# A change to a kernel

A Trainium2 kernel in raw Bass. Each change is traced through the code before it is run; then its result is given, and at the end why.

## The reference

~~~python
import numpy as np
import jax
import jax.numpy as jnp
def _softmax(x, axis=-1):
    return jax.nn.softmax(x, axis=axis)
def _gelu(x):
    return jax.nn.gelu(x, approximate=True)
def _silu(x):
    return jax.nn.silu(x)
def _sigmoid(x):
    return jax.nn.sigmoid(x)
def _layernorm(x, axis=-1, eps=1e-05):
    m = jnp.mean(x, axis=axis, keepdims=True)
    v = jnp.var(x, axis=axis, keepdims=True)
    return (x - m) / jnp.sqrt(v + eps)
def _scatter_add(tgt, idx, src, axis=0):
    return tgt.at[idx].add(src)
def _segment_sum(src, seg, n):
    return jax.ops.segment_sum(src, seg, n)
kernel_name = 'mk_rec_standalone_d1_rec_r8_61f274'
def setup_inputs(seed: int=0):
    np.random.seed(seed)
    _w = jnp.asarray
    def _rec_inputs():
        import jax
        import jax.numpy as jnp
        _rk = jax.random.key(seed)
        r_x_emb = -0.000849101 + 1.0004 * jax.random.normal(jax.random.fold_in(_rk, 1), (512, 39, 16), jnp.float32)
        return r_x_emb
    r_x_emb = _rec_inputs()
    def _L0_rec_setup():
        import jax, jax.numpy as jnp
        import numpy as np
        NUM_FIELD = 39
        CIN_SIZE = [128, 128]
        EMBED_DIM = 16
        BATCH = 256
        key = jax.random.key(seed)
        k1, k2, k3 = jax.random.split(key, 3)
        x_emb = jax.random.normal(k1, (BATCH, NUM_FIELD, EMBED_DIM), dtype=jnp.float32)
        W0 = jax.random.normal(k2, (CIN_SIZE[0], NUM_FIELD * NUM_FIELD), dtype=jnp.float32) * 0.02
        W1 = jax.random.normal(k3, (CIN_SIZE[1], CIN_SIZE[0] * NUM_FIELD), dtype=jnp.float32) * 0.02
        return {'x_emb': x_emb, 'W0': W0, 'W1': W1}
    _L0_rec_all = _L0_rec_setup()
    _L0_rec_in = {k: v for k, v in _L0_rec_all.items() if k in ('W0', 'W1')}
    del _L0_rec_all
    return {'r_x_emb': r_x_emb, 'L0_rec_W0': _L0_rec_in['W0'], 'L0_rec_W1': _L0_rec_in['W1']}
def reference(r_x_emb, L0_rec_W0, L0_rec_W1):
    import jax
    import jax.numpy as jnp
    def _L0_rec_ref(x_emb, W0, W1):
        import jax, jax.numpy as jnp
        import numpy as np
        NUM_FIELD = 39
        CIN_SIZE = [128, 128]
        EMBED_DIM = 16
        BATCH = 256
        B, F, D = x_emb.shape
        x = x_emb
        outs = []
        for W in (W0, W1):
            last = x.shape[1]
            inter = (x[:, :, None, :] * x_emb[:, None, :, :]).reshape(B, last * F, D)
            x = jnp.einsum('bid,hi->bhd', inter, W)
            outs.append(x.sum(axis=-1))
        return jnp.concatenate(outs, axis=-1)
    y = _L0_rec_ref(r_x_emb, L0_rec_W0, L0_rec_W1)
    return y
_drawn_inputs = setup_inputs
def setup_inputs(seed=0):
    import zlib
    import numpy as np
    out = dict(_drawn_inputs(seed))
    spreads = {}
    factors = {}
    for name, (base, spread) in spreads.items():
        noise = np.random.default_rng([zlib.crc32(name.encode()), seed]).standard_normal(out[name].shape)
        drawn = base * np.exp(spread * noise) if base else spread * noise
        out[name] = jnp.asarray(drawn.astype(out[name].dtype))
    for name, factor in factors.items():
        out[name] = (out[name] * factor).astype(out[name].dtype)
    return out
~~~

## The kernel

This version passes the check below. Lines that stand in the diff are not repeated here, as marked.

~~~python
from contextlib import ExitStack
import concourse.bass as bass
import numpy as np
from concourse import mybir
F32 = mybir.dt.float32
F32R = mybir.dt.float32r
ALU = mybir.AluOpType
ACT = mybir.ActivationFunctionType
P = 128
B = 512
F = 39
D = 16
H = 128
COLS = B * D
CW = 512
CHUNKS = COLS // CW
GROUP = P // D
GROUPS = CW // P
FO = F + 1
GW = GROUP * FO
FULL = 6
# ... lines 22 to 29 stand in the diff
SQUARE_ROWS = (0, 32, 64, 96)
def plan_pairs():
    room = {i: FULL * ROW_FIELD.count(i) for i in range(F)}
    owned = {i: [] for i in range(F)}
    def place(pair, seen):
        for i in sorted(set(pair), key=lambda i: len(owned[i]) - room[i]):
            if i in seen:
                continue
            seen.add(i)
            if len(owned[i]) < room[i]:
                owned[i].append(pair)
                return True
            for other in list(owned[i]):
                if other[0] != other[1] and place(other, seen):
                    owned[i].remove(other)
                    owned[i].append(pair)
                    return True
        return False
    for i in range(F):
        for j in range(i + 1, F):
            assert place((i, j), set())
    squares = [i for i in range(F) if not place((i, i), set())]
    assert len(squares) == F * (F + 1) // 2 - FULL * P
    pairs = []
# ... lines 54 to 60 stand in the diff
            return ctx.enter_context(nc.sbuf_tensor(name, shape, dt))
        def ps(name, shape):
# ... lines 63 to 87 stand in the diff
        x1t_low = sb("x1t_low", [P, CW], F32R)
        xg_in = sb("xg_in", [P, 2, GROUPS, F])
        xg = sb("xg", [P, 2, 2, GROUPS, F], F32R)
        blocks = sb("blocks", [P, 2, 2, GROUPS, GW], F32R)
        sums = sb("sums", [P, 2, HALF])
        placed = [ps(f"placed{k}", [P, 2 * CW]) for k in range(2)]
# ... lines 94 to 110 stand in the diff
        xg_high_done = sem("xg_high_done")
        xg_low_done = sem("xg_low_done")
        blocks_loaded = [sem(f"blocks_loaded{k}") for k in range(2)]
        placed_done = sem("placed_done")
        z_done = sem("z_done")
        squares_done = sem("squares_done")
        high_done = sem("high_done")
        low_a_done = sem("low_a_done")
# ... lines 119 to 124 stand in the diff
        p_done = sem("p_done")
        p_high_done = sem("p_high_done")
        p_low_done = sem("p_low_done")
        out_done = sem("out_done")
# ... lines 129 to 142 stand in the diff
            return isinstance(m, int) and (m, k) == (MIDDLE, 1)
        def last_two(m, k):
            last = ((m, 0) if k == 1 else (m - 1, 1)) if seen(m, k) >= 1 else None
# ... lines 146 to 173 stand in the diff
                if seen(m, k) >= 2:
                    sp.wait_ge(p_done, GROUPS * (c - 1))
                for b in range(GROUP):
                    rows = slice(D * b, D * b + D)
                    sp.dma_start(blocks[rows, k, :, :, FO * b:FO * b + F].bitcast(F32),
                                 xg[rows, k].bitcast(F32)).then_inc(blocks_loaded[k], 16)
            def store(h):
                sp.wait_ge(x1_sums, h + 1)
                sp.dma_start(out[0:H, h * HALF:(h + 1) * HALF], sums[:, 0, :]).then_inc(stored, 16)
# ... lines 183 to 202 stand in the diff
                chunk(m, 1)
            chunk(MIDDLE, 0)
            chunk(MIDDLE, 1)
            store(0)
            chunk(END - 2, 0)
# ... lines 208 to 215 stand in the diff
        def _(pool):
            def split_x(m, k):
                pool.wait_ge(x_high_done, 2 * m + k + 1)
                lower = x_split[64:P, k, :]
                pool.tensor_tensor(lower, x_in[64:P, slot(2 * m + k)], lower.bitcast(F32), ALU.subtract)\
                    .then_inc(x_low_done, 1)
            def split_xg(m, k):
                c = 2 * m + k
                pool.wait_ge(xg_high_done, c + 1)
                if seen(m, k) >= 2:
                    pool.wait_ge(blocks_loaded[k], 16 * GROUP * m)
                pool.tensor_tensor(xg[:, k, 1], xg_in[:, k], xg[:, k, 0].bitcast(F32), ALU.subtract)\
                    .then_inc(xg_low_done, 1)
# ... lines 229 to 238 stand in the diff
                pool.wait_ge(x_low_done, min(c + 2, CHUNKS) if isinstance(c, int) else c + 2)
                low(m, k, 1)
                split_xg(m, k)
                low(m, k, 2)
                pool.wait_ge(high_done, STEPS * c + STEPS)
                pool.wait_ge(low_b_done, STEPS * c + STEPS - 1)
                lower = z_high[64:P, TILES - 1, :]
                pool.tensor_tensor(lower, squares[64:P, :], lower.bitcast(F32), ALU.subtract)\
                    .then_inc(low_b_done, 1)
                if more:
                    pool.wait_ge(low_b_done, STEPS * c + STEPS)
                    low(*following(m, k), 0)
                if split_next:
                    pool.wait_ge(low_b_done, STEPS * c + STEPS + 1)
                    split_x(m + 1, k)
            pool.memset(blocks[:, :, :, :, :].bitcast(F32), 0.0).then_inc(blocks_zero, 1)
            low(0, 0, 0)
            pool.wait_ge(blocks_zero, 1)
            pool.wait_ge(low_b_done, 1)
            pool.wait_ge(x_low_done, 1)
            split_x(0, 1)
            chunk(0, 0)
            chunk(0, 1)
            with pool.Fori(1, END) as m:
                chunk(m, 0)
                chunk(m, 1)
            chunk(END, 0, split_next=False)
            chunk(END, 1, split_next=False, more=False)
        @block.scalar
        def _(act):
            def split_x(m, k):
# ... lines 270 to 276 stand in the diff
                act.wait_ge(xg_loaded[k], 16 * (m + 1))
                if seen(m, k) >= 2:
                    act.wait_ge(blocks_loaded[k], 16 * GROUP * m)
                act.activation(xg[:, k, 0], xg_in[:, k], ACT.Copy).then_inc(xg_high_done, 1)
# ... lines 281 to 327 stand in the diff
                if before:
                    p_to_high(*before, 2)
                high(m, k, 2)
                if before:
                    p_to_high(*before, 3)
# ... lines 333 to 340 stand in the diff
                    out_to_sbuf(0)
                    act.wait_ge(x1_sums, 1)
# ... lines 343 to 349 stand in the diff
                        high(*then, 0)
                    if split_next:
                        split_x(m + 1, k)
                if last:
# ... lines 354 to 369 stand in the diff
                           ACT.Copy).then_inc(blocks_ones, 1)
# ... lines 371 to 378 stand in the diff
                chunk(m, 0)
                chunk(m, 1)
            chunk(END, 0, split_next=False)
# ... lines 382 to 388 stand in the diff
        @block.vector
# ... lines 390 to 438 stand in the diff
                    p_to_low(*before, 2)
                if before:
                    p_to_low(*before, 3)
# ... lines 442 to 449 stand in the diff
                    sum_x1(0)
                if last:
                    p_to_low(*last, 0)
                if more:
                    product(*then, 1)
# ... lines 455 to 484 stand in the diff
                chunk(m, 0)
                chunk(m, 1)
# ... lines 487 to 494 stand in the diff
        @block.tensor
# ... lines 496 to 512 stand in the diff
                if s == 0 and seen(m, k) >= 2:
# ... lines 514 to 519 stand in the diff
                    pe.wait_ge(low_a_done, 3 * c + s + 1)
                    for t in (2 * s, 2 * s + 1):
                        pe.matmul(acc, w0_high[:, t, :], z_high[:, t, :], start=(t == 0), stop=False)
                        pe.matmul(acc, w0_high[:, t, :], z_low[:, t, :], start=False, stop=False)
# ... lines 524 to 535 stand in the diff
                    pe.wait_ge(turned_low, c + 1)
                    pe.wait_ge(blocks_loaded[k], 16 * GROUP * (m + 1))
                if acc is None:
                    acc = p_acc[g % 2][:, 0:GW]
                    if g >= 2 or seen(m, k) >= 1:
                        pe.wait_ge(p_low_done, GROUPS * c + g - 1)
                rows = slice(g * P, (g + 1) * P)
                x_high, x_low = (blocks[:, k, n, g, :] for n in range(2))
                pe.matmul(acc, x1t_high[:, rows], x_high, start=True, stop=False)
# ... lines 545 to 564 stand in the diff
                    if middle(m, k) and s == 2:
                        pe.wait_ge(out_copied, 1)
                    if s == 0 and before:
                        group(*before, GROUPS - 1)
                    if s == 0 and last:
# ... lines 570 to 580 stand in the diff
                chunk(m, 0)
                chunk(m, 1)
            chunk(MIDDLE, 0)
            chunk(MIDDLE, 1)
            with pe.Fori(MIDDLE + 1, END) as m:
                chunk(m, 0)
                chunk(m, 1)
# ... lines 588 to 595 stand in the diff
            layer1(1)
def kernel(r_x_emb, L0_rec_W0, L0_rec_W1):
    import concourse.bacc as bacc
# ... lines 599 to 630 stand in the diff
    nc = bacc.Bacc("TRN2", target_bir_lowering=False, num_devices=1)
    args = [nc.dram_tensor(name, a.shape, F32, kind="ExternalInput").ap() for name, a in ins.items()]
    out = nc.dram_tensor("out_t", (2 * H, B), F32, kind="ExternalOutput").ap()
    build(nc, *args, out)
    r = run_bass_kernel_spmd(nc, [ins], core_ids=[0])
    return np.ascontiguousarray(r.results[0]["out_t"].T)
~~~

## The check

Each version is built for the chip and then run in the instruction-level simulator with its race detector on. The run must end, and the outputs must be finite and agree with the reference within bounds. A version can fail by a data race, a semaphore race, a deadlock, NaN or inf, wrong values, a read of memory that it has not written, or a refusal by the build. The simulator fills memory that was never written with NaN and refuses most reads of bytes that still belong to an earlier tile. The race detector takes semaphore waits and drains, with what follows from them, as order. Queue order serves between TensorE's matmuls and transposes, except in the row-tile case below; on another engine it does not order a compute instruction's write after an earlier compute instruction's read, whatever the distance. It also counts as data races, when nothing orders them, two engines on one PSUM bank and 32-partition quadrant, reads included; two matmuls from different row tiles of one tiling mode into one bank and quadrant; and two Pool instructions in which different Q7 cores both read or both write the same 16 partitions, the cores being counted from each operand's start partition. A wait on an engine's compute instruction covers its earlier compute instructions. Most reads of SBUF or PSUM bytes last written under another tensor's name are refused, padding included.

## Change 1, to the kernel above

~~~diff
--- before.py
+++ after.py
@@ -22,8 +22,11 @@
 TILES = FULL + 1
 STEPS = TILES // 2 + 1
 HALF = B // 2
-PARTS = 3
-PJ = F // PARTS
+SENT = 2
+PUTS = STEPS - 1
+HC = CHUNKS // 2
+CB = B // CHUNKS
+WARM = 3
 XS = 3
 ROW_FIELD = (list(range(F)) + list(range(64 - F)) + list(range(F)) + list(range(64 - F, F)))
 ROW_FIELD += list(range(P - len(ROW_FIELD)))
@@ -54,7 +57,7 @@
     for i in ROW_FIELD:
         pairs.append([(i, sum(pair) - i) for pair in (owned[i].pop() for _ in range(FULL))])
     return pairs, squares
-def build(nc, x_rows, x_groups, placing, identity, owner, w0_ij, w0_ji, w1, out):
+def build(nc, x_rows, x_sent, x_groups, placing, identity, owner, w0, w1, out):
     ctx = ExitStack()
     with ctx:
         def sb(name, shape, dt=F32):
@@ -63,25 +66,27 @@
             return ctx.enter_context(nc.psum_tensor(name, shape, F32))
         def sem(name):
             return ctx.enter_context(nc.semaphore(name))
-        with nc.sbuf_tensor("landed", [P, (3 * TILES + F) * H], F32) as landed:
-            placing_in = landed[:, 0:TILES * H].rearrange("p (t n) -> p t n", n=H)
-            w0_in = landed[:, TILES * H:2 * TILES * H].rearrange("p (t n) -> p t n", n=H)
-            w0_ji_in = landed[:, 2 * TILES * H:3 * TILES * H].rearrange("p (t n) -> p t n", n=H)
-            w1_in = landed[:, 3 * TILES * H:].rearrange("p (j n) -> p j n", n=H)
-        p_high = sb("p_high", [P, FO, HALF], F32R)
-        p_low = sb("p_low", [P, FO, HALF], F32R)
+        with nc.sbuf_tensor("landed", [P, 2 * HC * FO * CB], F32) as landed:
+            place_in = landed[:, 2 * TILES * H:(3 * TILES - SENT) * H].rearrange("p (t n) -> p t n", n=H)
+            w0_in = landed[:, 0:2 * TILES * H].rearrange("p (a t n) -> p a t n", a=2, n=H)
+            w1_in = landed[:, (HC + HC // 2) * FO * CB:(HC + HC // 2) * FO * CB + F * H]\
+                .rearrange("p (j n) -> p j n", n=H)
+        p_high = sb("p_high", [P, HC, FO, CB], F32R)
+        p_low = sb("p_low", [P, HC, FO, CB], F32R)
         w0_high = sb("w0_high", [P, TILES, H], F32R)
         w0_low = sb("w0_low", [P, FULL, H], F32R)
         w1_high = sb("w1_high", [P, F, H], F32R)
         w1_low = sb("w1_low", [P, F, H], F32R)
-        place = sb("place", [P, TILES, P], F32R)
+        place = sb("place", [P, TILES - SENT, P], F32R)
         ident = sb("ident", [P, P])
         ones8 = sb("ones8", [P, GROUP])
         x_in = sb("x_in", [P, XS * CW])
+        x_j = sb("x_j", [P, 2, SENT * CW])
         x_split = sb("x_split", [P, 2, CW], F32R)
-        z = sb("z", [P, 2, 2 * CW])
         squares = sb("squares", [P, CW])
         z_high = sb("z_high", [P, TILES, CW], F32R)
+        with nc.sbuf_tensor("z", [P, FULL, CW], F32) as z:
+            pass
         z_low = sb("z_low", [P, FULL, CW], F32R)
         x1 = sb("x1", [P, CW])
         x1t_high = sb("x1t_high", [P, CW], F32R)
@@ -94,17 +99,23 @@
         x1_acc = [ps(f"x1_acc{k}", [P, CW]) for k in range(2)]
         turned = x1_acc
         p_acc = [ps(f"p_acc{k}", [P, CW]) for k in range(2)]
-        out_acc = p_acc[1][:, 0:HALF]
-        constants_in = [sem(f"constants_in{k}") for k in range(3)]
-        w0_loaded = sem("w0_loaded")
-        w1_loaded = [sem(f"w1_loaded{n}") for n in range(PARTS)]
+        out_acc = [p_acc[1][:, 0:HALF], x1_acc[1][:, 0:HALF]]
+        last_turned = [x1_acc[0][:, 0:CW // 2], placed[0][:, CW:CW + CW // 2]]
+        last_acc = [a[:, 0:GW] for a in (*p_acc, *placed)]
+        zeros_ready = sem("zeros_ready")
+        place_loaded = sem("place_loaded")
+        place_ready = sem("place_ready")
+        ident_loaded = sem("ident_loaded")
+        ones_loaded = sem("ones_loaded")
+        w0_loaded = [sem(f"w0_loaded{n}") for n in range(2)]
+        w1_loaded = sem("w1_loaded")
+        w0_summed = sem("w0_summed")
         weights_high = sem("weights_high")
         weights_low = sem("weights_low")
-        w0_summed = sem("w0_summed")
-        place_ready = sem("place_ready")
         blocks_zero = sem("blocks_zero")
         blocks_ones = sem("blocks_ones")
         x_loaded = [sem(f"x_loaded{k}") for k in range(2)]
+        x_j_loaded = [sem(f"x_j_loaded{k}") for k in range(2)]
         xg_loaded = [sem(f"xg_loaded{k}") for k in range(2)]
         x_high_done = sem("x_high_done")
         x_low_done = sem("x_low_done")
@@ -119,6 +130,7 @@
         low_b_done = sem("low_b_done")
         step_done = sem("step_done")
         x1_out = sem("x1_out")
+        last_x1_out = sem("last_x1_out")
         x1_turned = sem("x1_turned")
         turned_high = sem("turned_high")
         turned_low = sem("turned_low")
@@ -129,14 +141,19 @@
         out_copied = sem("out_copied")
         x1_sums = sem("x1_sums")
         stored = sem("stored")
-        W0_DONE = 3
-        W1_DONE = W0_DONE + PARTS
+        W0_DONE = 4
+        W1_DONE = W0_DONE + HC - 2
         MIDDLE, END = CHUNKS // 4, CHUNKS // 2 - 1
         block = ctx.enter_context(nc.Block())
         def slot(c):
             return bass.ds((c % XS) * CW, CW)
-        def batch(c, g):
-            return bass.ds((c % (CHUNKS // 2)) * (GROUPS * GROUP) + g * GROUP, GROUP)
+        def p_of(p, c, g):
+            return p[:, bass.ds(c % HC, 1), :, g * GROUP:(g + 1) * GROUP].squeeze(1)
+        def w1_part(m, k):
+            first = (F + 2) // 6
+            return bass.ds((m - 1) * (F // 3) + k * first, F // 3 - first if k else first)
+        def put_count(c, s):
+            return PUTS * c + {2: 1, 1: 2, 3: 3}[s]
         def seen(m, k):
             return min(2 * m + k, 2) if isinstance(m, int) else 2
         def middle(m, k):
@@ -146,28 +163,32 @@
             return last, (m - 1, k) if seen(m, k) >= 2 else None
         def following(m, k):
             return (m, 1) if k == 0 else (m + 1, 0)
-        last_acc = [a[:, 0:GW] for a in (*p_acc, *placed)]
         @block.sync
         def _(sp):
             def load_x(c, k):
                 sp.dma_start(x_in[:, slot(c)], x_rows[:, bass.ds(c * CW, CW)]).then_inc(x_loaded[k], 16)
+            def load_x_j(c, k):
+                sp.dma_start(x_j[:, k, :], x_sent[:, c * SENT * CW:(c + 1) * SENT * CW]).then_inc(x_j_loaded[k], 16)
             def load_xg(c, k):
                 sp.dma_start(xg_in[:, k], x_groups[:, bass.ds(c * GROUPS, GROUPS), :])\
                     .then_inc(xg_loaded[k], 16)
-            def chunk(m, k, load_ahead=True, load_g=True):
-                c = 2 * m + k
+            def chunk(m, k, load_ahead=True, load_next=True):
+                c = 2 * m + k
+                sent_at, to, at = (c + 2) * SENT * CW, (c + XS) % XS * CW, (c + XS) * CW
+                if not isinstance(m, int):
+                    sent_at, to, at = sp.snap(sent_at), sp.snap(to), sp.snap(at)
+                if load_next:
+                    sp.wait_ge(z_done, 3 * c + 1)
+                    sp.dma_start(x_j[:, k, :], x_sent[:, bass.ds(sent_at, SENT * CW)])\
+                        .then_inc(x_j_loaded[k], 16)
                 if load_ahead:
-                    to, at = (c + XS) % XS * CW, (c + XS) * CW
-                    if not isinstance(m, int):
-                        to, at = sp.snap(to), sp.snap(at)
-                    sp.wait_ge(x_low_done, c + 1)
                     sp.wait_ge(z_done, 3 * c + 3)
                     sp.wait_ge(x_loaded[1 - k], 16 * (m + 1 + k))
                     sp.dma_start(x_in[:, bass.ds(to, CW)], x_rows[:, bass.ds(at, CW)])\
                         .then_inc(x_loaded[1 - k], 16)
                 sp.wait_ge(xg_high_done, c + 1)
                 sp.wait_ge(xg_low_done, c + 1)
-                if load_g:
+                if load_next:
                     load_xg(c + 2, k)
                 if seen(m, k) == 0:
                     sp.wait_ge(blocks_ones, 1)
@@ -183,20 +204,20 @@
                 sp.wait_ge(out_copied, h + 1)
                 sp.dma_start(out[H:2 * H, h * HALF:(h + 1) * HALF], sums[:, 1, :]).then_inc(stored, 16)
             load_x(0, 0)
-            sp.dma_start(placing_in, placing[:, :, :]).then_inc(constants_in[0], 16)
-            sp.dma_start(w0_in, w0_ij[:, :, :]).then_inc(w0_loaded, 16)
-            sp.dma_start(w0_ji_in, w0_ji[:, :, :]).then_inc(w0_loaded, 16)
+            load_x_j(0, 0)
+            sp.dma_start(w0_in[:, :, 0:SENT], w0[:, :, 0:SENT]).then_inc(w0_loaded[0], 16)
+            sp.dma_start(place_in, placing[:, :, :]).then_inc(place_loaded, 16)
+            sp.dma_start(w0_in[:, :, SENT:], w0[:, :, SENT:]).then_inc(w0_loaded[1], 16)
             load_x(1, 1)
+            load_x_j(1, 1)
             for k in range(2):
                 load_xg(k, k)
-            sp.dma_start(ones8[:, :], owner[:, :]).then_inc(constants_in[2], 16)
-            sp.dma_start(ident[:, :], identity[:, :]).then_inc(constants_in[1], 16)
+            sp.dma_start(ones8[:, :], owner[:, :]).then_inc(ones_loaded, 16)
+            sp.dma_start(ident[:, :], identity[:, :]).then_inc(ident_loaded, 16)
             sp.wait_ge(x_loaded[0], 16)
             load_x(2, 0)
-            for n in range(PARTS):
-                at = slice(n * PJ, (n + 1) * PJ)
-                sp.dma_start(w1_in[:, at, :], w1[:, at, :]).then_inc(w1_loaded[n], 16)
             chunk(0, 0)
+            sp.dma_start(w1_in, w1[:, :, :]).then_inc(w1_loaded, 16)
             chunk(0, 1)
             with sp.Fori(1, MIDDLE) as m:
                 chunk(m, 0)
@@ -208,8 +229,8 @@
             chunk(END - 2, 1)
             chunk(END - 1, 0)
             chunk(END - 1, 1, load_ahead=False)
-            chunk(END, 0, load_ahead=False, load_g=False)
-            chunk(END, 1, load_ahead=False, load_g=False)
+            chunk(END, 0, load_ahead=False, load_next=False)
+            chunk(END, 1, load_ahead=False, load_next=False)
             store(1)
             sp.wait_ge(stored, 4 * 16)
         @block.gpsimd
@@ -229,10 +250,8 @@
             def low(m, k, s):
                 c = 2 * m + k
                 pool.wait_ge(high_done, STEPS * c + s + 1)
-                if seen(m, k) >= 1:
-                    pool.wait_ge(step_done, STEPS * (c - 1) + s + 1)
-                pool.tensor_tensor(z_low[:, 2 * s + 1, :], z[:, (k + s) % 2, CW:2 * CW],
-                                   z_high[:, 2 * s + 1, :].bitcast(F32), ALU.subtract)\
+                t = 2 * s + 1
+                pool.tensor_tensor(z_low[:, t, :], z[:, t, :], z_high[:, t, :].bitcast(F32), ALU.subtract)\
                     .then_inc(low_b_done, 1)
             def chunk(m, k, split_next=True, more=True):
                 c = 2 * m + k
@@ -270,7 +289,7 @@
                 c = 2 * m + k
                 act.wait_ge(x_loaded[k], 16 * (m + 1))
                 if seen(m, k) >= 2:
-                    act.wait_ge(placed_done, STEPS * (c - 1))
+                    act.wait_ge(placed_done, PUTS * (c - 1))
                 act.activation(x_split[:, k, :], x_in[:, slot(c)], ACT.Copy).then_inc(x_high_done, 1)
             def split_xg(m, k):
                 c = 2 * m + k
@@ -281,47 +300,52 @@
             def high(m, k, s):
                 c = 2 * m + k
                 act.wait_ge(z_done, 3 * c + s + 1)
-                if seen(m, k) >= 1:
-                    act.wait_ge(step_done, STEPS * (c - 1) + s + 1)
-                act.activation(z_high[:, 2 * s:2 * s + 2, :], z[:, (k + s) % 2, :], ACT.Copy)\
+                tiles = slice(2 * s, 2 * s + 2)
+                act.activation(z_high[:, tiles, :], z[:, tiles, :], ACT.Copy)\
                     .then_inc(high_done, 1)
             def square(m, k):
                 c = 2 * m + k
-                act.wait_ge(placed_done, STEPS * (c + 1))
+                act.wait_ge(placed_done, put_count(c, 3))
                 if seen(m, k) >= 1:
                     act.wait_ge(step_done, STEPS * c)
                     act.wait_ge(low_b_done, STEPS * c)
                 act.activation(squares[64:P, :], placed[1][64:P, 0:CW], ACT.Square).then_inc(squares_done, 1)
                 act.wait_ge(squares_done, c + 1)
                 act.activation(z_high[:, TILES - 1, :], placed[1][:, 0:CW], ACT.Square).then_inc(high_done, 1)
-            def x1_to_sbuf(m, k):
+            def x1_to_sbuf(m, k, cols=CW):
                 c = 2 * m + k
                 act.wait_ge(step_done, STEPS * (c + 1))
                 if seen(m, k) >= 1:
                     act.wait_ge(x1_turned, c)
-                act.activation(x1[:, :], x1_acc[k][:, :], ACT.Copy).then_inc(x1_out, 1)
+                act.activation(x1[:, 0:cols], x1_acc[k][:, 0:cols], ACT.Copy).then_inc(x1_out, 1)
             def turned_to_high(m, k):
                 c = 2 * m + k
                 act.wait_ge(x1_turned, c + 1)
                 if seen(m, k) >= 1:
                     act.wait_ge(p_done, GROUPS * c)
                 act.activation(x1t_high[:, :], turned[k][:, :], ACT.Copy).then_inc(turned_high, 1)
+            def last_turned_to_high(half):
+                act.wait_ge(x1_turned, CHUNKS + half)
+                if half == 0:
+                    act.wait_ge(p_done, GROUPS * (CHUNKS - 1))
+                at = slice(half * CW // 2, (half + 1) * CW // 2)
+                act.activation(x1t_high[:, at], last_turned[half], ACT.Copy).then_inc(turned_high, 1)
             def p_to_high(m, k, g, acc=None):
                 c = 2 * m + k
                 acc = p_acc[g % 2][:, 0:GW] if acc is None else acc
                 act.wait_ge(p_done, GROUPS * c + g + 1)
-                act.activation(p_high[:, :, batch(c, g)], acc.rearrange("p (b j) -> p j b", b=GROUP),
+                act.activation(p_of(p_high, c, g), acc.rearrange("p (b j) -> p j b", b=GROUP),
                                ACT.Copy).then_inc(p_high_done, 1)
-            def split_w1(part):
-                act.wait_ge(w1_loaded[part], 16)
-                at = slice(part * PJ, (part + 1) * PJ)
+            def split_w1(m, k):
+                act.wait_ge(w1_loaded, 16)
+                at = w1_part(m, k)
                 act.activation(w1_high[:, at, :], w1_in[:, at, :], ACT.Copy).then_inc(weights_high, 1)
             def out_to_sbuf(h):
                 act.wait_ge(out_done, h + 1)
                 if h >= 1:
                     act.wait_ge(stored, 2 * 16 * h)
-                act.activation(sums[:, 1, :], out_acc, ACT.Copy).then_inc(out_copied, 1)
-            def chunk(m, k, split_next=True, more=True):
+                act.activation(sums[:, 1, :], out_acc[h], ACT.Copy).then_inc(out_copied, 1)
+            def chunk(m, k, split_next=True, more=True, w1=False):
                 last, before = last_two(m, k)
                 then = following(m, k)
                 split_xg(m, k)
@@ -333,8 +357,8 @@
                 if last:
                     turned_to_high(*last)
                 square(m, k)
-                if seen(m, k) < 2:
-                    split_w1(2 * k)
+                if w1:
+                    split_w1(m, k)
                 if middle(m, k):
                     high(*then, 0)
                     split_x(m + 1, k)
@@ -343,7 +367,7 @@
                     p_to_high(*last, 0)
                 else:
                     if seen(m, k) == 1:
-                        act.wait_ge(weights_low, W1_DONE)
+                        act.wait_ge(weights_low, W0_DONE)
                     if last:
                         p_to_high(*last, 0)
                     if more:
@@ -354,16 +378,19 @@
                     p_to_high(*last, 1)
                 if more:
                     high(*then, 1)
-                x1_to_sbuf(m, k)
-                if seen(m, k) == 0:
-                    split_w1(1)
+                x1_to_sbuf(m, k, CW if more else CW // 2)
+            def split_w0(part, tiles):
+                act.wait_ge(w0_summed, part + 1)
+                act.activation(w0_high[:, tiles, :], w0_in[:, 0, tiles], ACT.Copy).then_inc(weights_high, 1)
             split_x(0, 0)
-            act.wait_ge(w0_summed, 1)
-            act.activation(w0_high[:, :, :], w0_in, ACT.Copy).then_inc(weights_high, 1)
+            act.wait_ge(place_loaded, 16)
+            act.activation(place[:, :, :], place_in, ACT.Copy).then_inc(place_ready, 1)
+            split_w0(0, slice(0, SENT))
             high(0, 0, 0)
+            high(0, 0, 1)
+            split_w0(1, slice(SENT, TILES))
             split_x(0, 1)
-            high(0, 0, 1)
-            act.wait_ge(constants_in[2], 16)
+            act.wait_ge(ones_loaded, 16)
             act.wait_ge(blocks_zero, 1)
             act.activation(blocks[:, :, 0, :, F::FO],
                            ones8[:, :].unsqueeze(1).unsqueeze(1).to_broadcast([P, 2, GROUPS, GROUP]),
@@ -371,8 +398,8 @@
             chunk(0, 0)
             chunk(0, 1)
             with act.Fori(1, MIDDLE) as m:
-                chunk(m, 0)
-                chunk(m, 1)
+                chunk(m, 0, w1=True)
+                chunk(m, 1, w1=True)
             chunk(MIDDLE, 0)
             chunk(MIDDLE, 1)
             with act.Fori(MIDDLE + 1, END) as m:
@@ -382,7 +409,8 @@
             chunk(END, 1, split_next=False, more=False)
             p_to_high(END, 0, 2)
             p_to_high(END, 0, 3)
-            turned_to_high(END, 1)
+            for half in range(2):
+                last_turned_to_high(half)
             for g in range(GROUPS):
                 p_to_high(END, 1, g, acc=last_acc[g])
             out_to_sbuf(1)
@@ -390,49 +418,58 @@
         def _(dve):
             def product(m, k, s):
                 c = 2 * m + k
-                dve.wait_ge(placed_done, STEPS * c + s + 1)
-                if s == 2:
-                    dve.wait_ge(low_a_done, 3 * c + 1)
-                    dve.wait_ge(low_b_done, STEPS * c + 1)
-                elif seen(m, k) >= 1:
-                    dve.wait_ge(low_a_done, 3 * (c - 1) + s + 2)
-                    dve.wait_ge(low_b_done, STEPS * (c - 1) + s + 2)
-                dve.tensor_tensor(z[:, (k + s) % 2, :].rearrange("p (t n) -> p t n", t=2),
-                                  placed[s % 2][:, :].rearrange("p (t n) -> p t n", t=2),
+                if s == 0:
+                    dve.wait_ge(x_loaded[k], 16 * (m + 1))
+                    dve.wait_ge(x_j_loaded[k], 16 * (m + 1))
+                    second = x_j[:, k, :]
+                else:
+                    dve.wait_ge(placed_done, put_count(c, s))
+                    second = placed[s % 2][:, :]
+                if seen(m, k) >= 1:
+                    dve.wait_ge(step_done, STEPS * (c - 1) + s + 1)
+                dve.tensor_tensor(z[:, 2 * s:2 * s + 2, :],
+                                  second.rearrange("p (t n) -> p t n", t=2),
                                   x_in[:, slot(c)].unsqueeze(1).to_broadcast([P, 2, CW]),
                                   ALU.mult).then_inc(z_done, 1)
             def low(m, k, s):
-                c = 2 * m + k
-                dve.wait_ge(high_done, STEPS * c + s + 1)
-                if seen(m, k) >= 1:
-                    dve.wait_ge(step_done, STEPS * (c - 1) + s + 1)
-                dve.tensor_tensor(z_low[:, 2 * s, :], z[:, (k + s) % 2, 0:CW],
-                                  z_high[:, 2 * s, :].bitcast(F32), ALU.subtract).then_inc(low_a_done, 1)
+                dve.wait_ge(high_done, STEPS * (2 * m + k) + s + 1)
+                t = 2 * s
+                dve.tensor_tensor(z_low[:, t, :], z[:, t, :], z_high[:, t, :].bitcast(F32), ALU.subtract)\
+                    .then_inc(low_a_done, 1)
             def turned_to_low(m, k):
                 dve.wait_ge(turned_high, 2 * m + k + 1)
                 dve.tensor_tensor(x1t_low[:, :], turned[k][:, :], x1t_high[:, :].bitcast(F32), ALU.subtract)\
                     .then_inc(turned_low, 1)
+            def last_turned_to_low(half):
+                dve.wait_ge(turned_high, CHUNKS + half)
+                at = slice(half * CW // 2, (half + 1) * CW // 2)
+                dve.tensor_tensor(x1t_low[:, at], last_turned[half], x1t_high[:, at].bitcast(F32),
+                                  ALU.subtract).then_inc(turned_low, 1)
             def p_to_low(m, k, g, acc=None):
                 c = 2 * m + k
                 acc = p_acc[g % 2][:, 0:GW] if acc is None else acc
                 dve.wait_ge(p_high_done, GROUPS * c + g + 1)
-                dve.tensor_tensor(p_low[:, :, batch(c, g)], acc.rearrange("p (b j) -> p j b", b=GROUP),
-                                  p_high[:, :, batch(c, g)].bitcast(F32), ALU.subtract)\
+                dve.tensor_tensor(p_of(p_low, c, g), acc.rearrange("p (b j) -> p j b", b=GROUP),
+                                  p_of(p_high, c, g).bitcast(F32), ALU.subtract)\
                     .then_inc(p_low_done, 1)
-            def split_w1(part):
-                dve.wait_ge(weights_high, 2 + part)
-                at = slice(part * PJ, (part + 1) * PJ)
+            def split_w1(m, k):
+                dve.wait_ge(weights_high, 2 * m + k + 1)
+                at = w1_part(m, k)
                 dve.tensor_tensor(w1_low[:, at, :], w1_in[:, at, :], w1_high[:, at, :].bitcast(F32),
                                   ALU.subtract).then_inc(weights_low, 1)
             def sum_x1(h):
                 dve.wait_ge(p_low_done, GROUPS * CHUNKS // 2 * (h + 1))
                 if h >= 1:
                     dve.wait_ge(stored, 2 * 16 * h)
-                dve.tensor_tensor(sums[:, 0, :], p_high[:, F, :].bitcast(F32), p_low[:, F, :].bitcast(F32),
+                dve.tensor_tensor(sums[:, 0, :], p_high[:, :, F, :].bitcast(F32), p_low[:, :, F, :].bitcast(F32),
                                   ALU.add).then_inc(x1_sums, 1)
-            def chunk(m, k, more=True):
+            def chunk(m, k, more=True, w1=False):
                 last, before = last_two(m, k)
                 then = following(m, k)
+                if w1:
+                    dve.wait_ge(weights_low, W0_DONE + 2 * m + k - 2)
+                elif isinstance(m, int) and (m, k) == (MIDDLE, 0):
+                    dve.wait_ge(weights_low, W1_DONE)
                 product(m, k, 2)
                 low(m, k, 1)
                 if before:
@@ -442,8 +479,8 @@
                 if last:
                     turned_to_low(*last)
                 low(m, k, 2)
-                if seen(m, k) < 2:
-                    split_w1(2 * k)
+                if w1:
+                    split_w1(m, k)
                 if more:
                     product(*then, 0)
                 if middle(m, k):
@@ -455,30 +492,35 @@
                     low(*then, 0)
                 if last:
                     p_to_low(*last, 1)
-                if seen(m, k) == 0:
-                    split_w1(1)
-            dve.wait_ge(constants_in[0], 16)
-            dve.tensor_copy(place[:, :, :], placing_in).then_inc(place_ready, 1)
+            def sum_w0(part, tiles):
+                dve.wait_ge(w0_loaded[part], 16)
+                dve.tensor_tensor(w0_in[:, 0, tiles], w0_in[:, 0, tiles], w0_in[:, 1, tiles], ALU.add)\
+                    .then_inc(w0_summed, 1)
+            def split_w0(part, tiles):
+                dve.wait_ge(weights_high, part + 1)
+                dve.tensor_tensor(w0_low[:, tiles, :], w0_in[:, 0, tiles], w0_high[:, tiles, :].bitcast(F32),
+                                  ALU.subtract).then_inc(weights_low, 1)
+            dve.memset(x1[:, :], 0.0).then_inc(zeros_ready, 1)
             dve.wait_ge(x_high_done, 1)
             lower = x_split[64:P, 0, :]
             dve.tensor_tensor(lower, x_in[64:P, 0:CW], lower.bitcast(F32), ALU.subtract).then_inc(x_low_done, 1)
-            dve.wait_ge(w0_loaded, 2 * 16)
-            dve.tensor_tensor(w0_in, w0_in, w0_ji_in, ALU.add).then_inc(w0_summed, 1)
             product(0, 0, 0)
-            dve.wait_ge(weights_high, 1)
-            dve.tensor_tensor(w0_low[:, :, :], w0_in[:, 0:FULL, :], w0_high[:, 0:FULL, :].bitcast(F32),
-                              ALU.subtract).then_inc(weights_low, 1)
+            sum_w0(0, slice(0, SENT))
+            product(0, 0, 1)
+            low(0, 0, 0)
+            split_w0(0, slice(0, SENT))
+            sum_w0(1, slice(SENT, TILES))
+            split_w0(1, slice(SENT, FULL))
             for at in (SQUARE_ROWS[1], SQUARE_ROWS[3]):
                 part = w0_high[at:at + 32, FULL, :]
-                dve.tensor_tensor(part, w0_in[at:at + 32, FULL, :], part.bitcast(F32), ALU.subtract)\
+                dve.tensor_tensor(part, w0_in[at:at + 32, 0, FULL], part.bitcast(F32), ALU.subtract)\
                     .then_inc(weights_low, 1)
-            low(0, 0, 0)
-            product(0, 0, 1)
+            low(0, 0, 1)
             chunk(0, 0)
             chunk(0, 1)
             with dve.Fori(1, MIDDLE) as m:
-                chunk(m, 0)
-                chunk(m, 1)
+                chunk(m, 0, w1=True)
+                chunk(m, 1, w1=True)
             chunk(MIDDLE, 0)
             chunk(MIDDLE, 1)
             with dve.Fori(MIDDLE + 1, END) as m:
@@ -487,8 +529,13 @@
             chunk(END, 0)
             chunk(END, 1, more=False)
             p_to_low(END, 0, 2)
+            dve.wait_ge(step_done, STEPS * CHUNKS)
+            dve.wait_ge(x1_turned, CHUNKS - 1)
+            at = slice(CW // 2, CW)
+            dve.tensor_copy(x1[:, at], x1_acc[1][:, at]).then_inc(last_x1_out, 1)
             p_to_low(END, 0, 3)
-            turned_to_low(END, 1)
+            for half in range(2):
+                last_turned_to_low(half)
             for g in range(GROUPS):
                 p_to_low(END, 1, g, acc=last_acc[g])
             sum_x1(1)
@@ -496,17 +543,17 @@
         def _(pe):
             def put_fields(m, k, s):
                 c = 2 * m + k
-                if s == 0:
+                if s == 2:
                     pe.wait_ge(x_low_done, c + 1)
-                if s == 0 and seen(m, k) >= 1:
-                    pe.wait_ge(z_done, 3 * c)
-                if s == 1 and seen(m, k) >= 1:
+                    if seen(m, k) >= 1:
+                        pe.wait_ge(z_done, 3 * c)
+                elif s == 1 and seen(m, k) >= 1:
                     pe.wait_ge(high_done, STEPS * c)
-                if s >= 2:
-                    pe.wait_ge(z_done, 3 * c + s - 1)
+                elif s == 3:
+                    pe.wait_ge(z_done, 3 * c + 2)
                 for n, t in enumerate(range(2 * s, min(2 * s + 2, TILES))):
-                    mm = pe.matmul(placed[s % 2][:, n * CW:(n + 1) * CW], place[:, t, :], x_split[:, k, :],
-                                   start=True, stop=True)
+                    mm = pe.matmul(placed[s % 2][:, n * CW:(n + 1) * CW], place[:, t - SENT, :],
+                                   x_split[:, k, :], start=True, stop=True)
                 mm.then_inc(placed_done, 1)
             def layer0(m, k, s):
                 c = 2 * m + k
@@ -514,6 +561,8 @@
                     pe.wait_ge(turned_low, c - 1)
                 pe.wait_ge(low_b_done, STEPS * c + s + 1)
                 acc = x1_acc[k][:, :]
+                if seen(m, k) == 0 and s <= 1:
+                    pe.wait_ge(weights_low, W0_DONE if s else 1)
                 if s == STEPS - 1:
                     mm = pe.matmul(acc, w0_high[:, FULL, :], z_high[:, FULL, :], start=False, stop=True)
                 else:
@@ -524,12 +573,21 @@
                         mm = pe.matmul(acc, w0_low[:, t, :], z_high[:, t, :], start=False, stop=False)
                 mm.then_inc(step_done, 1)
             def turn_x1(m, k):
-                c = 2 * m + k
-                pe.wait_ge(x1_out, c + 1)
+                if seen(m, k) == 0:
+                    pe.wait_ge(ident_loaded, 16)
+                pe.wait_ge(x1_out, 2 * m + k + 1)
                 for g in range(GROUPS):
                     at = slice(g * P, (g + 1) * P)
                     mm = pe.transpose(turned[k][:, at], x1[:, at], ident[:, :])
                 mm.then_inc(x1_turned, 1)
+            def turn_last_x1():
+                for half, out_of_acc in enumerate((x1_out, last_x1_out)):
+                    pe.wait_ge(out_of_acc, 1 if half else CHUNKS)
+                    for g in range(GROUPS // 2):
+                        at = (half * GROUPS // 2 + g) * P
+                        mm = pe.transpose(last_turned[half][:, g * P:(g + 1) * P], x1[:, at:at + P],
+                                          ident[:, :])
+                    mm.then_inc(x1_turned, 1)
             def group(m, k, g, acc=None):
                 c = 2 * m + k
                 if g == 0:
@@ -545,20 +603,21 @@
                 pe.matmul(acc, x1t_high[:, rows], x_low, start=False, stop=False)
                 pe.matmul(acc, x1t_low[:, rows], x_high, start=False, stop=True).then_inc(p_done, 1)
             def layer1(h):
+                acc = out_acc[h]
                 pe.wait_ge(p_low_done, GROUPS * CHUNKS // 2 * (h + 1))
                 pe.wait_ge(weights_low, W1_DONE)
                 for j in range(F):
-                    pe.matmul(out_acc, w1_high[:, j, :], p_high[:, j, :], start=(j == 0), stop=False)
-                    pe.matmul(out_acc, w1_high[:, j, :], p_low[:, j, :], start=False, stop=False)
-                    mm = pe.matmul(out_acc, w1_low[:, j, :], p_high[:, j, :], start=False, stop=(j == F - 1))
+                    pe.matmul(acc, w1_high[:, j, :], p_high[:, :, j, :], start=(j == 0), stop=False)
+                    pe.matmul(acc, w1_high[:, j, :], p_low[:, :, j, :], start=False, stop=False)
+                    mm = pe.matmul(acc, w1_low[:, j, :], p_high[:, :, j, :], start=False, stop=(j == F - 1))
                 mm.then_inc(out_done, 1)
             def chunk(m, k, ahead=True):
                 last, before = last_two(m, k)
                 for s in range(STEPS):
                     if s == 0:
-                        put_fields(m, k, STEPS - 1)
-                    elif ahead:
-                        put_fields(*following(m, k), s - 1)
+                        put_fields(m, k, 3)
+                    elif ahead and s < 3:
+                        put_fields(*following(m, k), 3 - s)
                     layer0(m, k, s)
                     if middle(m, k) and s == 1:
                         layer1(0)
@@ -570,11 +629,12 @@
                         turn_x1(*last)
                     if s >= 1 and last:
                         group(*last, s - 1)
+            pe.wait_ge(zeros_ready, 1)
+            for n in range(WARM):
+                pe.matmul(p_acc[0][:, :], x1[:, 0:P], x1[:, :], start=True, stop=True)
             pe.wait_ge(place_ready, 1)
-            for s in range(STEPS - 1):
+            for s in (2, 1):
                 put_fields(0, 0, s)
-            pe.wait_ge(weights_low, W0_DONE)
-            pe.wait_ge(constants_in[1], 16)
             chunk(0, 0)
             chunk(0, 1)
             with pe.Fori(1, MIDDLE) as m:
@@ -588,8 +648,9 @@
             chunk(END, 0)
             chunk(END, 1, ahead=False)
             group(END, 0, GROUPS - 1)
-            turn_x1(END, 1)
+            turn_last_x1()
             for g in range(GROUPS):
+                pe.wait_ge(turned_low, CHUNKS + g // 2)
                 if g < 2:
                     pe.wait_ge(p_low_done, GROUPS * (CHUNKS - 1) + g - 1)
                 group(END, 1, g, acc=last_acc[g])
@@ -599,32 +660,35 @@
     from concourse.bass_utils import run_bass_kernel_spmd
     x, w0, w1 = (np.asarray(a) for a in (r_x_emb, L0_rec_W0, L0_rec_W1))
     pairs, squares = plan_pairs()
-    placing = np.zeros((P, TILES, P), np.float32)
+    placing = np.zeros((P, TILES - SENT, P), np.float32)
     for p in range(P):
-        for t in range(FULL):
-            placing[[pairs[p][t][1], 64 + pairs[p][t][1]], t, p] = 1
+        for t in range(SENT, FULL):
+            placing[[pairs[p][t][1], 64 + pairs[p][t][1]], t - SENT, p] = 1
     for at in SQUARE_ROWS:
         for n, i in enumerate(squares):
-            placing[[i, 64 + i], FULL, at + n] = 1
+            placing[[i, 64 + i], FULL - SENT, at + n] = 1
     owner = np.repeat(np.eye(GROUP, dtype=np.float32), D, axis=0)
     w0 = w0.reshape(H, F, F)
-    w0_ij, w0_ji = (np.zeros((P, TILES, H), np.float32) for _ in range(2))
+    w0_pairs = np.zeros((P, 2, TILES, H), np.float32)
     for p in range(P):
         for t, (i, j) in enumerate(pairs[p]):
-            w0_ij[p, t] = w0[:, i, j]
+            w0_pairs[p, 0, t] = w0[:, i, j]
             if i != j:
-                w0_ji[p, t] = w0[:, j, i]
+                w0_pairs[p, 1, t] = w0[:, j, i]
     for at in SQUARE_ROWS:
         for n, i in enumerate(squares):
-            w0_ij[at + n, FULL] = w0[:, i, i]
+            w0_pairs[at + n, 0, FULL] = w0[:, i, i]
+    x_fields = x.transpose(1, 0, 2).reshape(F, COLS)
+    second = [[pairs[p][t][1] for t in range(SENT)] for p in range(P)]
     ins = {
-        "x_rows": x.transpose(1, 0, 2).reshape(F, COLS)[ROW_FIELD],
+        "x_rows": x_fields[ROW_FIELD],
+        "x_sent": x_fields[second].reshape(P, SENT, CHUNKS, CW).transpose(0, 2, 1, 3)
+                                  .reshape(P, CHUNKS * SENT * CW),
         "x_groups": x.transpose(0, 2, 1).reshape(B // GROUP, P, F).transpose(1, 0, 2),
         "placing": placing,
         "identity": np.eye(P, dtype=np.float32),
         "owner": owner,
-        "w0_ij": w0_ij,
-        "w0_ji": w0_ji,
+        "w0": w0_pairs,
         "w1": w1.reshape(H, H, F).transpose(1, 2, 0),
     }
     ins = {name: np.ascontiguousarray(a) for name, a in ins.items()}
~~~

### Trace

1. Hunks in order.
- Constants: SENT=2, PUTS=3, HC=8, CB=32, WARM=3, with STEPS=4, CHUNKS=16, END=7, MIDDLE=4.
- `landed` grows to 20480 floats, holding `w0_in`, `place_in` and `w1_in` under `p_high`/`p_low`. `x_j` is new, `place` has 5 tiles, `z` lies under `z_low`.
- PSUM views `out_acc`, `last_turned`, `last_acc`; new load semaphores, `zeros_ready`, `last_x1_out`.
- Sync: `x_j` loads, `w1` DMA moved, the `x_low_done` wait dropped.
- Pool/ACT/DVE: `z` indexed by tile, `w1` split in six parts, `w0` in two, last transpose halved.
- PE: put order 2, 1, 3, warm-up matmuls, new tail. Host: `x_sent`, `w0_pairs`.

2. Space, in bytes per partition: p 81920, w0 6656, w1 39936, place 2560, ident and ones 544, x_in 6144, x_j 8192, x_split 4096, squares 2048, z_high 14336, z_low 12288, x1 and x1t 6144, xg_in and xg 3744, blocks 20480, sums 2048. The sum is 211136, below about 208 KiB. `landed` and `z` equal in size what later covers them. PSUM stays 4+2+2 banks.

3. Does `w1_in` survive until it is split? It starts at float 15360, which is `p_low` slot 4 (10240+4*1280), and ends at 20352. Slot 4 covers j 0..9 and is first written in chunk (2,1). There DVE first waits `weights_low, W0_DONE + 2 * m + k - 2` = 7, so parts (1,0), (1,1), (2,0), j 0..18, have been read. Slot 5 (j 10..19) is written from (3,0) behind 8, j 0..25. Slot 6 (j 20..29) is written from (3,1) behind 9, j 0..31. Slot 7 comes in MIDDLE behind W1_DONE=10. ACT's reads are covered through `weights_high` at 2m+k+1: 3 for (1,0), 8 for (3,1), following the two `w0` increments.

4. `w0_in` (floats 0..1791) and `place_in` (1792..2431) lie under `p_high` slots 0 and 1. Slot 0 is first written in ACT chunk (0,1), behind `act.wait_ge(weights_low, W0_DONE)`. The four increments are `split_w0` twice and the two 32-row parts. The `place_in` read is ordered by `place_ready` to PE and `placed_done` back to ACT. The `w1` DMA touches bytes nobody else has used yet.

5. In-place `z`/`z_low`: can a product overwrite tiles PE still reads? `product` waits `step_done, STEPS*(c-1)+s+1`; for c=1, s=0 that is 1, after `layer0(0,0,0)`. Both `low` calls wait `high_done`, so ACT has read `z` before it is overwritten. Their dropped `step_done` waits follow from `high_done`, then `z_done`, then the product's wait. PE waits `low_a_done` and `low_b_done` before reading `z_low`, so each read finds the right name's bytes.

6. Put order: `placed_done` per chunk is 3c+1, 3c+2, 3c+3 for s=2, 1, 3, as `put_count` says. `placed[0]` is rewritten behind `z_done, 3 * c` (previous product 2). For `placed[1]`, put 3 waits `z_done, 3 * c + 2`; the next put 1 waits `high_done, STEPS * c`, which includes the previous square. `x_split` reuse waits 3(c-1), all puts of c-2.

7. Dropped wait `sp.wait_ge(x_low_done, c + 1)`: the remaining `z_done, 3 * c + 3` means product 2 ran, behind put 2, which waited `x_low_done, c + 1`. That also covers ACT's split read. `x_j[k]` is refilled behind `z_done, 3*c+1`; the last refill is c=13 for chunk 15. Each refill follows a product that waited the previous 16, so no wait can be met by a later DMA.

8. Start, for deadlock. DVE: memset, lower split, product 0, `sum_w0(0)`, product 1 (needs put 1, which needs `place_ready` and `x_low_done` 1), `low(0,0,0)` (ACT high 0, after `w0_summed` 1), then `split_w0(0)`, `sum_w0(1)`, `split_w0(1)` (`weights_high` 2, after ACT high 1, which needs only `z_done` 2). No cycle. PE step 0 waits `weights_low` 1 and reads only tiles 0 and 1; step 1 waits 4. Warm-up reads `x1` after `zeros_ready`; ACT overwrites it only after `step_done` 4.

9. Middle trip, c=4: DVE `product(then,1)` needs put 1 of c=5, at PE s=2. That needs c's square, and ACT reaches it after `turned_to_high`, whose transpose PE issues at s=0. PE's later `layer0(c,2)` needs `low(c,2)`, already queued before that product. The chain closes forward.

10. Tail: do ACT's `x1_to_sbuf` and DVE's `tensor_copy` both read bank `x1_acc[1]` unordered? The Trainium skill's PSUM page says two engines reading one bank and quadrant collide, even on disjoint columns. DVE's waits just before the copy give no order against ACT's `x1_to_sbuf(END, 1)`. But `p_to_low(END, 0, 2)` comes first and waits `p_high_done` 59, which ACT raises in `p_to_high(END, 0, 2)`, issued after `x1_to_sbuf`. A wait on an engine's compute instruction covers its earlier compute instructions, so the reads are ordered.

11. Half 0 goes to `x1_acc[0]`, whose readers ended at `turned_low` 15, waited by `group(END,0,0)`. Half 1 goes to the second bank of `placed[0]`, read last by product (END,1,2), before `last_x1_out`. `last_acc[2]` is that tensor's first bank; `placed[1]`'s last ACT reader precedes `x1_out` 16. Counts: `x1_turned` 16, 17; `turned_high` 16, 17; `turned_low` 16, 16, 17, 17 for g=0..3. `x1t_high` is overwritten behind `p_done` 60. Groups 0 and 1 wait `p_low_done` 59 and 60, freeing `p_acc`. `out_acc[1]` in `x1_acc[1]` is written after all `p_low_done`.

12. Operands: `sums[:, 0, :]` is [P,256] against `p_high[:, :, F, :]` [P,8,32]; `layer1` pairs the same shapes. Counts agree and batch order is chunk*32+g*8+b, as in the output. The earlier kernel paired [P,2,512] with [P,1024] in an activation; whether `tensor_tensor` demands equal shapes is not printed and stays a small doubt. A moving operand of 8 runs of 32 is within 512.

13. Values: `x_sent` reshapes to chunk-major pairs matching `x_j` tiles 0 and 1; placing uses t-SENT on both sides; `w0_pairs` holds ij and ji, which `sum_w0` adds. `x_j` carries exact fp32 fields. Argument order in `ins` matches `build`.

14. No fault found. The riskiest new access is the DVE copy from `x1_acc[1]` beside ACT's read, closed by `dve.wait_ge(p_high_done, GROUPS * c + g + 1)` in `p_to_low(END, 0, 2)`. Next is the `w1_in` overlay, closed by the per-chunk `weights_low` waits. The version is expected to pass, with the shape pairing of step 12 as the residual risk.

Verdict before the run: it passes the check (chance of passing: 84 in 100).

### Result

The version failed with a data race.

~~~text
RaceCondition: Single-core race (core 0)
READ(z) without proper synchronization with prior op WRITE(z_low) which is DVE instruction #12, but this READ is only synchronized with DVE instructions through #8.
Prior Instruction I-1217 : DVE TensorTensor wait:S[high_done]>=2 out=[dt.float32r@z_low_set+1024:[[3072, 128], [1, 512]]] in=[dt.float32@z_set+1024:[[3072, 128], [1, 512]], dt.float32@z_high_set+1024:[[3584, 128], [1, 512]]] op=AluOpType.subtract  update:S[low_a_done]++1
Current Instruction I-1221 : DVE TensorTensor wait:S[high_done]>=2 out=[dt.float32r@z_low_set+1024:[[3072, 128], [1, 512]]] in=[dt.float32@z_set+1024:[[3072, 128], [1, 512]], dt.float32@z_high_set+1024:[[3584, 128], [1, 512]]] op=AluOpType.subtract  update:S[low_a_done]++1
~~~

## Trying a fix

Both instructions of the message are the same call: `z_low` tile 2 (offset 1024) from `z` tile 2 behind `high_done` 2, which is DVE `low(0, 0, 1)`. Change 1 adds it at the end of the DVE start, as instruction 12, while `chunk(0, 0)` still runs `product(m, k, 2)` and then `low(m, k, 1)`. The sets share bytes now, so the second call reads as `z` what the first wrote as `z_low`; instruction 8 is `sum_w0(1)`, known through `weights_high` 2. The repeat would also put `low_a_done` one ahead of PE's `3 * c + s + 1` for good. A repair must subtract tile 2 once. The chunk's call serves every chunk, so the added start call has to go; a wait would keep the double subtraction and the wrong count. Pool's start makes only `low(0, 0, 0)`.

~~~diff
--- before.py
+++ after.py
@@ -516,5 +516,4 @@
                 dve.tensor_tensor(part, w0_in[at:at + 32, 0, FULL], part.bitcast(F32), ALU.subtract)\
                     .then_inc(weights_low, 1)
-            low(0, 0, 1)
             chunk(0, 0)
             chunk(0, 1)
~~~

With one subtraction per tile, the read of `z` follows `product(0, 0, 1)` through `z_done` and `high_done`, and `low_a_done` is again three per chunk. `product(0, 0, 2)` now comes first, needing only `placed_done` 1 from the start put, so no cycle arises. No space changes. The remaining risk is a fault hidden behind this early stop: the paired shapes in `sum_x1`, the halved tail, or the middle lines. The recounted waits there hold, so passing is likelier than not. Chance of passing: 80 in 100.

The patched version passed the check.

The pass confirms that the repeated call was the fault, and none of the risks named in the forecast showed. The patch cures the fault and gives up nothing else of the change; no other printed place repeats a `low`. The patched version was not run on a chip.

## Why change 1 failed

The rule, from the message, is that a DVE read of bytes that an earlier DVE instruction wrote must be ordered after that write by a wait or an explicit drain, or by what follows from one. The Trainium skill's page on the Vector engine likewise says that program order does not make a read safe after a write by the operation just before it. Before the change the start made no `low(0, 0, 1)` call, and `z` and `z_low` shared no bytes.

On a chip the count would harm too (not run): PE's `low_a_done` wait would pass one `low` early.

The trace in hindsight. Step 8 listed the DVE start only as far as `split_w0(1)`. It visited neither the two `part` subtractions nor the added call before `chunk(0, 0)`. Running the start and the first chunk together shows the repeat. The semaphore would have shown it too: one increment from `low(0, 0, 0)`, one from the extra call, one from the chunk's `low(m, k, 1)`. That is three where two calls belong, and `layer0(0, 0, 2)` waits for exactly 3, which is reached before `low(0, 0, 2)` has written tile 4.

Step 5 was therefore false in saying that PE waits "so each read finds the right name's bytes". It assumed one `low` per tile and checked only that ACT had read `z`, not whether DVE had already overwritten it. Step 14's "No fault found" fell with it. Step 2's sum and the counts in steps 3 and 10 recount correctly, and the patched version passes with them unchanged.

To carry over. When a change moves calls between a preamble and a pipelined loop body, list every instruction of preamble plus first trip and count each semaphore's increments per tile. Where an operation now works in place, a repeated call destroys its own input.
